# A change to a kernel

A Trainium2 kernel in raw Bass. Each change is traced through the code before it is run; then its result is given, and at the end why.

## The inputs

From the reference program:

~~~python
kernel_name = 'mk_adaln_d1_jaxref_r8_8c77eb'
~~~

The reference program's inputs, by name, type and shape:

~~~text
L0_attn_x: float32 [4, 512, 128]
L0_attn_Wd_q_w: float32 [128, 64]
L0_attn_Wd_q_b: float32 [64]
L0_attn_Wu_q_w: float32 [64, 128]
L0_attn_Wu_q_b: float32 [128]
L0_attn_Wq_r_w: float32 [64, 128]
L0_attn_Wq_r_b: float32 [128]
L0_attn_Wk_r_w: float32 [128, 128]
L0_attn_Wk_r_b: float32 [128]
L0_attn_Wd_kv_w: float32 [128, 64]
L0_attn_Wd_kv_b: float32 [64]
L0_attn_Wu_k_w: float32 [64, 128]
L0_attn_Wu_k_b: float32 [128]
L0_attn_Wu_v_w: float32 [64, 128]
L0_attn_Wu_v_b: float32 [128]
L0_attn_Wo_w: float32 [128, 128]
L0_attn_Wo_b: float32 [128]
L0_ffn_Wqkv: float32 [6, 128, 3072]
L0_ffn_q_scale: float32 [6, 64]
L0_ffn_k_scale: float32 [6, 64]
L0_ffn_Wo: float32 [6, 1024, 128]
L0_ffn_ln_g: float32 [6, 128]
L0_ffn_ln_b: float32 [6, 128]
L0_ffn_W1: float32 [6, 128, 682]
L0_ffn_b1: float32 [6, 682]
L0_ffn_W2: float32 [6, 341, 128]
L0_ffn_b2: float32 [6, 128]
L0_c: float32 [4, 128]
L0_wmod: float32 [128, 768]
~~~

## The kernel

This version passes the check below. Parts that the changes do not touch are left out, as marked.

~~~python
import itertools
from contextlib import ExitStack
import numpy as np
import concourse.bass as bass
from concourse import mybir
F32 = mybir.dt.float32
F32R = mybir.dt.float32r
BF16 = mybir.dt.bfloat16
ALU = mybir.AluOpType
ACT = mybir.ActivationFunctionType
AX_X = mybir.AxisListType.X
AX_XY = mybir.AxisListType.XY
P = 128
B, T, D = 4, 512, 128
TT = T // P
AH, AD = 16, 8
AQ = 64
AG = 4
NG = AH // AG
DEPTH, H, DH, WIN = 6, 16, 64, 32
INNER = H * DH
HP = H // 2
NWIN = T // WIN
DI = int(D * 4 * 2 / 3)
DI_CHUNKS = [(c, min(P, DI - c)) for c in range(0, DI, P)]
NC = len(DI_CHUNKS)
EPS = 1e-5
NEG = -1e30
GT = 4
WCH = INNER // 2
NRAW, NSWAP, NSQ = 4, 4, 4
SC = 32
HU = H // 2
MU = HU // 2
UT = 2 * MU
LT = 2 * B * UT
LB = 2 * B * TT
NT = DEPTH * LT
NB = DEPTH * LB
LAG = GT + 4
BATCH = 2 * TT
VEC = {}
# ... lines 43 to 50 left out
NVEC = len(VEC)
class Once:
    def __init__(self, engine):
        self.engine, self.passed = engine, {}
    def wait_ge(self, sem, value):
        if value > self.passed.get(sem.name, 0):
            self.passed[sem.name] = value
            self.engine.wait_ge(sem, value)
class Ring:
    def __init__(self, banks, filled, emptied):
        self.banks, self.filled, self.emptied = banks, filled, emptied
        self.turn, self.order, self.by, self.nth, self.counts = {}, [], {}, {}, {}
    def take(self, by, *step):
        self.turn[step] = len(self.order)
        self.order.append(step)
        self.counts[by] = self.nth[step] = self.counts.get(by, 0) + 1
        self.by[step] = by
    def bank(self, *step):
        return self.banks[self.turn[step] % len(self.banks)]
    def fills(self, *step):
        return self.filled
    def empties(self, *step):
        return self.emptied[self.by[step]]
    def full(self, *step):
        return self.filled, self.turn[step] + 1
    def empty(self, *step):
        return self.empties(*step), self.nth[step]
    def free(self, *step):
        k = self.turn[step] - len(self.banks)
        return self.empty(*self.order[k]) if k >= 0 else (self.filled, 0)
def order_a():
    steps = [("mod",)]
# ... lines 83 to 97 left out
    def maxima(b, g):
        for t in range(TT):
            for h in range(g * AG, g * AG + AG):
                steps.append(("maxima", b, h, t))
                yield
    def finish(b):
        for step in (("oT", b), ("proj", b), ("norm2", b)):
            steps.append(step)
            yield
        steps.append(("rT", b))
    for _ in prepare(0):
        pass
    for _ in maxima(0, 0):
# ... lines 111 to 145 left out
        for _ in later:
            pass
        finishing = finish(b)
    for _ in finishing:
        pass
    return steps
def tile(n):
    i, n = divmod(n, LT)
    k, j = divmod(n, UT)
    return i, k // 2, k % 2, j // MU, (k % 2) * MU + j % MU
def where(n):
    i, n = divmod(n, LB)
    k, t = divmod(n, TT)
    return i, k // 2, k % 2, t
FIRST = tuple((0, kind, half) for kind, half in ((0, 0), (1, 0), (0, 1), (1, 1), ("v", 0), ("v", 1), ("w1", 0),
                                                 ("w1", 1)))
def order_b():
    steps = [("split", *FIRST[0]), ("load", *FIRST[2]), ("split", *FIRST[1]), ("load", *FIRST[3])]
    steps += [("load_wo", 0, 0), ("load_wo", 0, 1), ("load_w2", 0), ("shift_parts", 0)]
    side = {}
    def at(n, *step):
        side.setdefault(n, []).append(step)
    for i in range(DEPTH):
# ... lines 169 to 182 left out
        for half in range(2):
# ... lines 184 to 191 left out
            m = n + 1 + 3 + NC + half
            at(m, "load", i + 1, "w1", half)
            at(m + 1, "split", i + 1, "w1", half)
        at(n + 2 + 3 + NC, "load_w2", i + 1)
    def project():
        for n in range(NT + LAG):
            if n % GT == 0 and 1 <= n <= NT:
                steps.append(("square_sums", n // GT - 1))
            if n >= LAG:
                steps.append(("scale", n - LAG))
            if n % GT == 3 and GT < n <= NT + 3:
                steps.append(("norm_parts", n // GT - 1))
            if (n + 1) % (2 * UT) == 0 and n + 1 < NT:
                steps.append(("shift_parts", (n + 1) // (2 * UT)))
            if n < NT:
                steps.append(("heads", n))
            if n % 2 == 0 and 4 <= n < NT + 4:
                steps.append(("rotate", n - 4))
                steps.append(("rotate", n - 3))
            if n % 2 == 1 and n < NT:
                steps.append(("swap", n - 1))
            if n % GT == 1 and GT < n <= NT + 1:
                steps.append(("norms", n // GT - 1))
            if n % GT == 3 and GT < n <= NT + 3:
                steps.append(("norm_rows", n // GT - 1))
            yield
    def aside(n):
        steps.extend(side.pop(n, []))
    def attention():
        steps.append(("values", 0))
        steps.append(("scores", 0))
        steps.append(("sums", 0))
        for n in range(NB):
            yield
            steps.append(("blocks", n))
            steps.append(("move", n))
            if n + 1 < NB:
                steps.append(("scores", n + 1))
            aside(n - 0.5)
            yield
            if n + 1 < NB:
                steps.append(("values", n + 1))
                steps.append(("sums", n + 1))
            if n:
                steps.append(("product", n - 1))
            steps.append(("apply", n))
            aside(n)
        steps.append(("product", NB - 1))
    projecting = project()
    for n in range(2 * UT + 1):
        next(projecting)
        k = 2 + n // 2
        if n % 2 == 0 and k < len(FIRST):
            steps.append(("split", *FIRST[k]))
            if k + 2 < len(FIRST):
                steps.append(("load", *FIRST[k + 2]))
    for _ in attention():
        next(projecting, None)
    for n in sorted(side):
        aside(n)
    return steps
def build(nc, a, out):
    ctx = ExitStack()
    sem = lambda name: ctx.enter_context(nc.semaphore(name))
    def sb(scope, name, shape, dt=F32):
        return scope.enter_context(nc.sbuf_tensor(name, shape, dt))
    psum = ctx.enter_context(nc.psum_tensor("psum", [P, 8, 512], F32))
    bank = lambda i: psum[:, i, :]
    def ring(name, banks):
        return Ring([bank(i) for i in banks], sem(f"s_{name}_filled"),
                    {by: sem(f"s_{name}_emptied_{by}") for by in ("dve", "act")})
    ident = sb(ctx, "ident", [P, P])
    vecs = sb(ctx, "vecs", [P, NVEC])
    xT = sb(ctx, "xT", [P, B, T])
    rT = sb(ctx, "rT", [P, B, T])
    mod = sb(ctx, "mod", [P, 6, B])
    stats = sb(ctx, "stats", [P, TT, 6])
# ... lines 269 to 272 left out
    xn = sb(ctx, "xn", [P, TT, P])
    vec = lambda key, n=P: vecs[0:n, VEC[key]:VEC[key] + 1]
    xn_all = xn[:, :, :].rearrange("p t d -> p (t d)")
    sa = ExitStack()
# ... lines 277 to 322 left out
    wo = sb(ctx, "wo", [P, HP, D])
# ... lines 324 to 328 left out
    raw = sb(ctx, "raw", [P, NRAW, T])
    swapped = sb(ctx, "swapped", [P, NSWAP, T])
# ... lines 331 to 345 left out
    sdiff = sb(ctx, "sdiff", [P, HU, 2 * WIN])
    px = sb(ctx, "px", [P, 2, HU, WIN])
    pt = sb(ctx, "pt", [P, 2, HU, WIN])
    pxT = sb(ctx, "pxT", [P, 2, 2, HU, WIN])
# ... lines 350 to 374 left out
    s_mod = sem("s_mod_op")
    s_stats, s_mv, s_std, s_rstd, s_xn = (sem(f"s_{n}") for n in ("stats", "mv", "std", "rstd", "xn"))
    s_qk = sem("s_qk")
    s_hi = sem("s_hi")
# ... lines 379 to 385 left out
    def before(plan, kind, step):
        return sum(s[0] == kind for s in plan[:plan.index(step)])
    maxima_before = {s: [t for t in plan_a[:plan_a.index(s)] if t[0] == "maxima"][-1] for s in plan_a
                     if s[0] == "spread"}
# ... lines 390 to 397 left out
    for step in plan_b:
        if step[0] in ("values", "apply", "token_major", "feature_major", "gate", "write_out"):
            bank_b.take("act", *step)
        if step[0] in ("product", "up", "down"):
# ... lines 402 to 408 left out
        if step[0] == "split":
            splits.append(step[1:])
    s_cb = sem("s_constants_b_loaded")
    s_wraw = [sem("s_wraw0_loaded"), sem("s_wraw1_loaded")]
    s_wo = [sem("s_wo0_loaded"), sem("s_wo1_loaded")]
    s_w2 = sem("s_w2_loaded")
    s_fill_p, s_fill_d = sem("s_fills_pool"), sem("s_fills_dve")
    s_split_d, s_split_p = sem("s_split_dve"), sem("s_split_pool")
    s_xhi, s_xlo = sem("s_xs_hi"), sem("s_xs_lo")
    s_heads, s_raw, s_sq, s_cos = sem("s_heads"), sem("s_raw"), sem("s_sq"), sem("s_cos")
    s_swap = [sem(f"s_swap{k}") for k in range(NSWAP // 2)]
    s_sin, s_rot = sem("s_sin"), sem("s_rotated")
    s_ssum, s_nsq, s_ln, s_y0 = sem("s_square_sums"), sem("s_nsq"), sem("s_ln"), sem("s_rnorm_guess")
    s_newton, s_parts = sem("s_rnorm_op"), sem("s_rn_parts")
    s_scb, s_smax, s_sdiff, s_px = sem("s_scores"), sem("s_smax"), sem("s_sdiff"), sem("s_px")
    s_sum, s_pn, s_pt, s_pxT = sem("s_prob_sums"), sem("s_pn"), sem("s_pt"), [sem("s_pxT_even"), sem("s_pxT_odd")]
    s_v0z = sem("s_v0_zeros")
    s_v0 = [sem("s_v0_even"), sem("s_v0_odd")]
    s_rd = sem("s_rd")
    s_xs = sem("s_xs")
    s_statsb, s_mvb, s_var, s_rstdb, s_nmr, s_xnb = (sem(f"s_{n}_b") for n in ("stats", "mv", "var", "rstd", "nmr", "xn"))
    s_hn, s_hhi, s_hlo = sem("s_hn"), sem("s_hn_hi"), sem("s_hn_lo")
    s_y = sem("s_y")
    s_out = sem("s_out")
    NFIRST = len(FIRST)
    def split_done(i, kind, half):
        k = splits.index((i, kind, half))
        return (s_split_d, 2 * k + 2) if k < NFIRST else (s_split_p, 2 * (k - NFIRST) + 2)
    def split_begun(i, kind, half):
        s, n = split_done(i, kind, half)
        return s, n - 1
    def raw_loaded(i, kind, half):
        k = loads.index((i, kind, half))
        return s_wraw[k % 2], 16 * (k // 2 + 1)
    def v0_loaded(n):
        return s_v0[n % 2], 16 * sum(1 if m % TT == 0 else 2 for m in range(n % 2, n + 1, 2))
    def last_heads(i, which, half):
        return i * LT + (B - 1) * 2 * UT + half * UT + which * MU + MU - 1
    def last_unit(i, half):
        return i * LB + (B - 1) * BATCH + half * TT + TT - 1
    def scaled_tile(n, j):
        return (n // TT) * UT + MU + j
    def tensor(engine):
        pe = Once(engine)
        def transpose_tiles(into, src):
            for t in range(TT):
                m = engine.transpose(into[:, t * P:(t + 1) * P], src(t), ident[:, :])
            return m
        def mm3(into, lhs, rhs):
            engine.matmul(into, lhs[0], rhs[0], start=True, stop=False)
            engine.matmul(into, lhs[0], rhs[1], start=False, stop=False)
            return engine.matmul(into, lhs[1], rhs[0], start=False, stop=True)
        pe.wait_ge(s_const, 32)
        for step in plan_a:
            kind, *k = step
            if bank_a.turn.get(step) is not None:
                bk, fills = bank_a.bank(*step), bank_a.fills(*step)
            if kind == "mod":
# ... lines 467 to 471 left out
            elif kind == "xT":
                pe.wait_ge(s_x, 48)
                pe.wait_ge(*bank_a.free(*step))
                transpose_tiles(bk, lambda t: x0[:, k[0] * TT + t, :]).then_inc(fills, 1)
            elif kind == "hT":
                pe.wait_ge(s_xn, TT * nth_a["norm", k[0]] + (TT - 1) * before(plan_a, "norm2", ("norm", k[0])))
                pe.wait_ge(*bank_a.free(*step))
                transpose_tiles(bk, lambda t: xn[:, t, :]).then_inc(fills, 1)
            elif kind == "ct":
                b, n = k
# ... lines 482 to 485 left out
            elif kind == "rope":
# ... lines 487 to 491 left out
                pe.wait_ge(*bank_a.free(*step))
                engine.matmul(bk, w, src[:, :], start=True, stop=True).then_inc(fills, 1)
            elif kind == "v":
                pe.wait_ge(*bank_a.free(*step))
# ... lines 496 to 543 left out
            elif kind == "divide":
                b, g = k
                pe.wait_ge(s_sums, nth_a["sums", b, g])
                pe.wait_ge(*bank_a.free(*step))
                transpose_tiles(bk, lambda t: oG[:, t * P:(t + 1) * P]).then_inc(fills, 1)
            elif kind == "oT":
                pe.wait_ge(*bank_a.empty("divide", k[0], NG - 1))
                pe.wait_ge(*bank_a.free(*step))
                transpose_tiles(bk, lambda t: otok[:, t, :, :].rearrange("p h d -> p (h d)")).then_inc(fills, 1)
            elif kind == "proj":
                pe.wait_ge(*bank_a.empty("oT", k[0]))
                pe.wait_ge(*bank_a.free(*step))
                engine.matmul(bk, wo_a[:, :], oT[:, :], start=True, stop=True).then_inc(fills, 1)
            elif kind == "norm2":
                pe.wait_ge(s_x1, k[0] + 1)
                pe.wait_ge(*bank_a.free(*step))
                transpose_tiles(bk, lambda t: xT[:, k[0], t * P:(t + 1) * P]).then_inc(fills, 1)
            elif kind == "rT":
                pe.wait_ge(*bank_a.empty("norm2", k[0]))
                pe.wait_ge(*bank_a.free(*step))
                transpose_tiles(bk, lambda t: xn[:, t, :]).then_inc(fills, 1)
        pe.wait_ge(*end_a)
        pe.wait_ge(s_cb, 64)
        for step in plan_b:
# ... lines 568 to 587 left out
            elif kind == "norms":
# ... lines 589 to 591 left out
                pe.wait_ge(*bank_n.free(*step))
                transpose_tiles(into, lambda t: nsq[:, t * P:(t + 1) * P]).then_inc(bank_n.fills(*step), 1)
            elif kind == "norm_rows":
                g, = k
# ... lines 596 to 608 left out
            elif kind == "scores":
# ... lines 610 to 615 left out
                for j in range(MU):
                    pe.wait_ge(*bank_n.empty("scale", scaled_tile(n, j)))
                    for s_ in range(2):
                        for w_ in range(2):
                            win, m_ = 4 * t + 2 * w_ + s_, half * MU + j
                            last = j == MU - 1 and s_ == 1 and w_ == 1
                            m = engine.matmul(bank(4)[64 * w_:64 * w_ + 64, (j * 2 + s_) * 64:][:, 0:64],
                                              qz[:, m_, win, :, :].rearrange("p h q -> p (h q)"),
                                              kT[:, m_, win * WIN:(win + 2) * WIN], start=False, stop=last,
                                              skip_group_check=True)
                m.then_inc(s_scb, 1)
            elif kind == "values":
                n, = k
                i, b, half, t = where(n)
                pe.wait_ge(*split_done(i, "v", half))
                pe.wait_ge(*bank_b.free(*step))
                mm3(bk, [p_[:, b % 2, WIN + t * P:WIN + (t + 1) * P] for p_ in (xs_hi, xs_lo)],
                    [w_[:, half, :] for w_ in (wv_hi, wv_lo)]).then_inc(fills, 1)
            elif kind == "apply":
                n, = k
                pe.wait_ge(s_pxT[n % 2], 128 * (n // 2 + 1))
                pe.wait_ge(s_v0z, n // TT + 1)
                pe.wait_ge(*v0_loaded(n))
                pe.wait_ge(*bank_b.empty("values", n))
                pe.wait_ge(*bank_b.free(*step))
                for j in range(MU):
                    for s_ in range(2):
                        for hp in range(2):
                            m = engine.matmul(bk[64 * hp:64 * hp + 64, (2 * j + s_) * 64:(2 * j + s_) * 64 + 64],
                                              (v1 if s_ else v0)[:, n % 2, 2 * j + hp, :], pxT[:, hp, :, 2 * j + s_, :],
                                              start=True, stop=True)
                m.then_inc(fills, 1)
            elif kind == "product":
                n, = k
                i, b, half, t = where(n)
                pe.wait_ge(*bank_b.empty("apply", n))
                pe.wait_ge(s_wo[half], 16 * (i + 1))
                pe.wait_ge(*bank_b.free(*step))
                for j in range(MU):
                    m = engine.matmul(bk[:, 0:P], wo[:, half * MU + j, :], onT[:, j, :], start=j == 0, stop=j == MU - 1)
                m.then_inc(fills, 1)
            elif kind == "token_major":
                f, = k
                pe.wait_ge(s_xs, 2 * (f + 1))
                pe.wait_ge(*bank_b.free(*step))
                transpose_tiles(bk, lambda t: xs[:, t * P:(t + 1) * P]).then_inc(fills, 1)
            elif kind == "feature_major":
                f, = k
                pe.wait_ge(s_xnb, f + 1)
                pe.wait_ge(*bank_b.free(*step))
                transpose_tiles(bk, lambda t: xn[:, t, :]).then_inc(fills, 1)
            elif kind in ("gate", "up"):
                f, c = k
                c0, n = DI_CHUNKS[c]
                c0 += DI if kind == "gate" else 0
                pe.wait_ge(s_hlo, f + 1)
                pe.wait_ge(*split_done(f // B, "w1", 0))
                pe.wait_ge(*split_done(f // B, "w1", 1))
                pe.wait_ge(*bank_b.free(*step))
                mm3(bk[0:n, :], (w1_hi[:, c0:c0 + n], w1_lo[:, c0:c0 + n]), (hn_hi[:, :], hn_lo[:, :])).then_inc(fills, 1)
# ... lines 676 to 682 left out
                    m = engine.matmul(bk, w2[0:n, c, :], hid[0:n, c, :], start=c == 0, stop=c == NC - 1)
                m.then_inc(fills, 1)
            elif kind == "write_out":
                b, = k
                pe.wait_ge(s_y, b + 1)
                pe.wait_ge(*bank_b.free(*step))
                transpose_tiles(bk, lambda t: xT[:, b, t * P:(t + 1) * P]).then_inc(fills, 1)
    halves = ((slice(0, 64), 0), (slice(64, P), 1))
    mod_made = (s_mod, 8)
    def last_norm(step):
        norms = [s for s in plan_a[:plan_a.index(step)] if s[0] in ("norm", "norm2")]
        return (("hT" if norms[-1][0] == "norm" else "rT"), norms[-1][1]) if norms else None
    def norms_to(step):
        return sum(s[0] in ("norm", "norm2") for s in plan_a[:plan_a.index(step) + 1])
    def swapped_in(n):
        return s_swap[n // 2 % 2], 64 * (n // 4 + 1)
    def vector(engine):
        dve = Once(engine)
        def normalise(step, src):
            n = norms_to(step)
            if last_norm(step):
                dve.wait_ge(*bank_a.full(*last_norm(step)))
            for t in range(TT):
                engine.bn_stats(stats[:, t, :], src(t)).then_inc(s_stats, 1)
            dve.wait_ge(s_stats, TT * n)
            for t in range(TT):
                engine.bn_aggr(mv[:, t, :], stats[:, t, :]).then_inc(s_mv, 1)
            dve.wait_ge(s_std, n)
            engine.reciprocal(rstd[:, :], rstd[:, :]).then_inc(s_rstd, 1)
            dve.wait_ge(s_rstd, n)
            for t in range(TT):
                m = engine.tensor_scalar(xn[:, t, :], src(t), mv[:, t, 0:1], rstd[:, t:t + 1], ALU.subtract, ALU.mult)
                if t < TT - 1:
                    m.then_inc(s_xn, 1)
            return m
        dve.wait_ge(s_const, 32)
        for step in plan_a:
            kind, *k = step
            if bank_a.turn.get(step) is not None:
                bk, empties = bank_a.bank(*step), bank_a.empties(*step)
            if kind == "mod":
# ... lines 724 to 744 left out
            elif kind == "norm":
                normalise(step, lambda t: x0[:, k[0] * TT + t, :]).then_inc(s_xn, 1)
            elif kind == "rope":
                b, n, j = k
# ... lines 749 to 818 left out
            elif kind == "norm2":
                dve.wait_ge(*bank_a.full(*step))
                normalise(step, lambda t: bk[:, t * P:(t + 1) * P]).then_inc(empties, 1)
        dve.wait_ge(*end_a)
        engine.memset(qz[:, :, :, :, :], 0.0).then_inc(s_fill_d, 1)
        engine.memset(pxT[:, :, :, :, :], 0.0).then_inc(s_fill_d, 1)
        for step in plan_b:
            kind, *k = step
            if step in bank_b.turn:
                bk, empties = bank_b.bank(*step), bank_b.empties(*step)
            if kind == "split":
                if splits.index(step[1:]) < NFIRST:
                    hi_, lo_ = w_parts[k[1]](k[2])
                    w_ = w_raw[:, loads.index(step[1:]) % 2, 0:hi_.shape[1]]
                    dve.wait_ge(*raw_loaded(*k))
                    engine.tensor_copy(hi_, w_).then_inc(s_split_d, 1)
                    dve.wait_ge(*split_begun(*k))
                    engine.tensor_tensor(lo_, w_, hi_.bitcast(F32), ALU.subtract).then_inc(s_split_d, 1)
            elif kind == "shift_parts":
                f, = k
                for j, (rows, late) in enumerate(halves):
                    hi_, lo_ = (w_[rows, f % 2, WIN + late:] for w_ in (xs_hi, xs_lo))
                    dve.wait_ge(s_xhi, 2 * f + j + 1)
                    engine.tensor_tensor(lo_, rT[rows, f % B, 0:T - late], hi_.bitcast(F32), ALU.subtract).then_inc(s_xlo, 1)
            elif kind == "heads":
                n, = k
# ... lines 845 to 860 left out
            elif kind == "scale":
                n, = k
                _, _, half, which, m_ = tile(n)
                slot, nb, r_ = n % (2 * GT), bank_n.bank(*step), n // (2 * UT)
                dve.wait_ge(s_fill_d, 1)
                dve.wait_ge(s_rot, n + 1)
                dve.wait_ge(s_scb, (r_ - 1) * BATCH + half * TT + TT)
                dve.wait_ge(*bank_n.full(*step))
                if which == 0:
                    for hp in range(2):
                        s_ = slice(64 * hp, 64 * hp + 64)
                        m = engine.tensor_tensor(qz[s_, m_, :, hp, :], u[s_, slot, :].rearrange("p (w q) -> p w q", q=WIN),
                                                 nb[s_, :].rearrange("p (w q) -> p w q", q=WIN), ALU.mult)
                    m.then_inc(bank_n.empties(*step), 1)
                else:
                    engine.tensor_tensor(kT[:, m_, WIN:], u[:, slot, :], nb, ALU.mult).then_inc(bank_n.empties(*step), 1)
            elif kind == "scores":
                n, = k
                sv = bank(4).rearrange("p (k j) -> p k j", j=2 * WIN)
                mb = smax[:, :].rearrange("p (k o) -> p k o", o=1).broadcast_to([P, HU, 2 * WIN])
                dve.wait_ge(s_scb, n + 1)
                engine.tensor_reduce(smax[:, :], sv, AX_X, ALU.max).then_inc(s_smax, 1)
                dve.wait_ge(s_smax, n + 1)
                dve.wait_ge(s_px, n)
                engine.tensor_tensor(sdiff[:, :, :], sv, mb, ALU.subtract).then_inc(s_sdiff, 1)
            elif kind == "sums":
                n, = k
                dve.wait_ge(s_px, n + 1)
                engine.tensor_reduce(rd[:, :], px[:, :, :, :].rearrange("p b k j -> p k b j"), AX_XY, ALU.add).then_inc(s_sum, 1)
                dve.wait_ge(s_sum, n + 1)
                engine.reciprocal(rd[:, :], rd[:, :]).then_inc(s_rd, 1)
            elif kind == "blocks":
                n, = k
                if n:
                    dve.wait_ge(s_pxT[(n - 1) % 2], 128 * ((n - 1) // 2 + 1))
                dve.wait_ge(s_pn, n + 1)
                engine.transpose(pt[:, :, :, :].rearrange("p b k q -> p (b k q)"),
                                 px[:, :, :, :].rearrange("p b k q -> p (b k q)")).then_inc(s_pt, 1)
            elif kind == "product":
                n, = k
                i, b, half, t = where(n)
                r_ = rT[:, b, t * P:(t + 1) * P].rearrange("p (w s q) -> p w s q", w=2, s=2)
                if half:
                    dve.wait_ge(*bank_b.empty("product", n - TT))
                dve.wait_ge(*bank_b.full(*step))
                engine.tensor_tensor(r_, bk[:, 0:P].rearrange("p (s w q) -> p w s q", w=2, s=2), r_,
                                     ALU.add).then_inc(empties, 1)
            elif kind == "statistics":
                f, = k
                dve.wait_ge(s_xnb, f)
# ... lines 911 to 935 left out
            elif kind == "write_out":
                b, = k
                dve.wait_ge(*bank_b.empty("down", (DEPTH - 1) * B + b))
                engine.scalar_tensor_tensor(out=xT[:, b, :], in0=rT[:, b, :], scalar=mod[:, 5, b:b + 1], in1=xT[:, b, :],
                                            op0=ALU.mult, op1=ALU.add).then_inc(s_y, 1)
    def scalar(engine):
        act = Once(engine)
        act.wait_ge(s_const, 32)
        for step in plan_a:
# ... lines 945 to 947 left out
            if kind == "mod":
                act.wait_ge(s_x, 48)
                engine.activation(sig[:, :], cT[:, :], ACT.Exp, scale=-1.0).then_inc(s_sig, 1)
            elif kind == "xT":
                act.wait_ge(*bank_a.full(*step))
# ... lines 953 to 1006 left out
        for step in plan_b:
            kind, *k = step
            if step in bank_b.turn:
                bk, empties = bank_b.bank(*step), bank_b.empties(*step)
            if kind == "shift_parts":
# ... lines 1012 to 1015 left out
                if f >= B:
                    act.wait_ge(*bank_b.empty("down", f - B))
                for rows, late in halves:
                    engine.copy(xs_hi[rows, f % 2, WIN + late:], rT[rows, f % B, 0:T - late]).then_inc(s_xhi, 1)
            elif kind == "heads":
                n, = k
                i, _, _, which, _ = tile(n)
                if n >= NRAW:
                    act.wait_ge(*swapped_in(n - NRAW))
                act.wait_ge(s_heads, n + 1)
                engine.mul(raw[:, n % NRAW, :], bank(n % 2), vec(("ks" if which else "qs", i))).then_inc(s_raw, 1)
                act.wait_ge(s_ssum, (n - NSQ) // GT + 1)
                engine.activation(sq[:, n % NSQ, :], bank(n % 2), ACT.Square).then_inc(s_sq, 1)
# ... lines 1029 to 1034 left out
            elif kind == "norms":
                g, = k
                act.wait_ge(*bank_n.empty(*step))
                engine.activation(rn_y, rn_x, ACT.Ln).then_inc(s_ln, 1)
                act.wait_ge(s_ln, g + 1)
                engine.activation(rn_y, rn_y, ACT.Exp, scale=-0.5).then_inc(s_y0, 1)
            elif kind == "norm_rows":
                g, = k
                if g >= 2:
                    act.wait_ge(*bank_n.full("scale", (g - 2) * GT + GT - 1))
                act.wait_ge(*bank_n.full(*step))
                engine.copy(rnT[:, g % 2, :], bank_n.bank(*step)[0:4 * GT, :]).then_inc(bank_n.empties(*step), 1)
            elif kind == "scores":
                n, = k
                act.wait_ge(s_pt, n)
                act.wait_ge(s_sdiff, n + 1)
                engine.activation(px[:, :, :, :].rearrange("p b k j -> p k b j"),
                                  sdiff[:, :, :].rearrange("p k (b j) -> p k b j", b=2), ACT.Exp,
                                  scale=8.0).then_inc(s_px, 1)
            elif kind == "values":
                n, = k
                act.wait_ge(s_fill_p, 8)
                if n:
                    act.wait_ge(*v0_loaded(n - 1))
                if n >= 2:
                    act.wait_ge(*bank_b.full("apply", n - 2))
                act.wait_ge(*bank_b.full(*step))
                engine.copy(v1[:, n % 2, :, :], bk.rearrange("p (h d) -> p h d", d=DH)).then_inc(empties, 1)
            elif kind == "apply":
                n, = k
                if n:
                    act.wait_ge(*bank_b.full("product", n - 1))
                act.wait_ge(*bank_b.full(*step))
                engine.copy(onT[:, :, :].rearrange("p k c -> p (k c)"), bk).then_inc(empties, 1)
            elif kind == "shifted":
# ... lines 1070 to 1074 left out
                engine.copy(xs[64:P, 0:1], zeroc[64:P, :])
                for rows, late in halves:
                    engine.copy(xs[rows, late:], rT[rows, f % B, 0:T - late]).then_inc(s_xs, 1)
            elif kind == "token_major":
                f, = k
                if f:
                    act.wait_ge(*bank_b.full("feature_major", f - 1))
                act.wait_ge(s_out, 16 * (f - (DEPTH - 1) * B))
                act.wait_ge(*bank_b.full(*step))
                engine.copy(xn_all, bk).then_inc(empties, 1)
# ... lines 1085 to 1109 left out
            elif kind == "write_out":
                b, = k
                act.wait_ge(*bank_b.full("feature_major", (DEPTH - 1) * B + b))
                act.wait_ge(*bank_b.full(*step))
                engine.copy(xn_all, bk).then_inc(empties, 1)
    def gpsimd(engine):
# ... lines 1116 to 1133 left out
        for step in plan_b:
            kind, *k = step
            if kind == "split":
                if splits.index(step[1:]) >= NFIRST:
# ... lines 1138 to 1145 left out
                    else:
                        pool.wait_ge(s_heads, last_heads(i - 1, w, half) + 1)
                    engine.tensor_copy(hi_, w_).then_inc(s_split_p, 1)
                    pool.wait_ge(*split_begun(*k))
                    engine.tensor_tensor(lo_, w_, hi_.bitcast(F32), ALU.subtract).then_inc(s_split_p, 1)
            elif kind == "sums":
                n, = k
                pool.wait_ge(s_rd, n + 1)
                r_ = rd[:, :].rearrange("p (b k j) -> p b k j", b=1, j=1).broadcast_to([P, 2, HU, WIN])
                engine.tensor_tensor(px[:, :, :, :], px[:, :, :, :], r_, ALU.mult).then_inc(s_pn, 1)
            elif kind == "rotate":
                n, = k
# ... lines 1158 to 1162 left out
                pool.wait_ge(s_cos, n + 1)
                engine.tensor_tensor(u[:, slot, :], u[:, slot, :], swapped[:, s_, :], ALU.add).then_inc(s_rot, 1)
            elif kind == "norm_parts":
                g, = k
# ... lines 1167 to 1177 left out
                if g:
                    pool.wait_ge(*bank_n.full("norm_rows", g - 1))
                engine.tensor_copy(r_hi.bitcast(F32R), r_).then_inc(s_newton, 1)
                pool.wait_ge(s_newton, 5 * g + 5)
                engine.tensor_tensor(r_lo, r_, r_hi, ALU.subtract).then_inc(s_parts, 1)
            elif kind == "values":
                n, = k
                if n % TT == 0:
                    if n >= 2:
                        pool.wait_ge(*bank_b.full("apply", n - 2))
                    engine.memset(v0[0:WIN, n % 2, :, :], 0.0).then_inc(s_v0z, 1)
            elif kind == "statistics":
# ... lines 1190 to 1198 left out
    def sync(engine):
        sp = Once(engine)
        def load(i, w, half):
            k_ = loads.index((i, w, half))
            src = a["w1"][i, :, half * DI:(half + 1) * DI] if w == "w1" else \
                a["wqkv"][i, :, (2 if w == "v" else w) * INNER + half * WCH:][:, 0:WCH]
            if k_ >= 2:
                sp.wait_ge(*split_done(*loads[k_ - 2]))
            engine.dma_start(w_raw[:, k_ % 2, 0:src.shape[1]], src).then_inc(s_wraw[k_ % 2], 16)
        engine.dma_start(ident[:, :], a["ident"]).then_inc(s_const, 16)
        engine.dma_start(vecs[:, :], a["vecs"]).then_inc(s_const, 16)
# ... lines 1210 to 1225 left out
        engine.dma_start(lam[:, :], a["lam"]).then_inc(s_a, 16)
        sp.wait_ge(*end_a)
        load(*FIRST[0])
        load(*FIRST[1])
# ... lines 1230 to 1233 left out
        for step in plan_b:
# ... lines 1235 to 1237 left out
            elif kind == "load_wo":
                i, half = k
                if i:
                    sp.wait_ge(*bank_b.full("product", last_unit(i - 1, half)))
                engine.dma_start(wo[:, half * HP // 2:(half + 1) * HP // 2, :],
                                 a["wo"][i, half * WCH:(half + 1) * WCH].rearrange("(m p) d -> p m d", p=P)
                                 ).then_inc(s_wo[half], 16)
            elif kind == "load_w2":
                i, = k
                if i:
                    sp.wait_ge(*bank_b.full("down", i * B - 1))
                for c, (c0, n) in enumerate(DI_CHUNKS):
                    engine.dma_start(w2[0:n, c, :], a["w2"][i, c0:c0 + n, :]).then_inc(s_w2, 16)
            elif kind == "swap":
                n, = k
                r_, s_ = n % NRAW, n % NSWAP
                sp.wait_ge(s_raw, n + 2)
                sp.wait_ge(s_rot, n - 2)
                for hp in range(2):
                    for half in range(2):
                        f, t_ = 64 * hp + 32 * half, 64 * hp + 32 * (1 - half)
                        engine.dma_start(swapped[t_:t_ + 32, s_:s_ + 2, :],
                                         raw[f:f + 32, r_:r_ + 2, :]).then_inc(s_swap[s_ // 2], 16)
            elif kind == "move":
                n, = k
                if n:
                    sp.wait_ge(*bank_b.full("apply", n - 1))
                else:
                    sp.wait_ge(s_fill_d, 2)
                sp.wait_ge(s_pt, n + 1)
                for w_ in range(2):
                    for hp in range(2):
                        for kb in range(2):
                            f, t_ = 64 * w_ + 32 * hp, 64 * w_ + 32 * kb
                            engine.dma_start(pxT[t_:t_ + 32, hp, w_, :, :],
                                             pt[f:f + 32, kb, :, :]).then_inc(s_pxT[n % 2], 16)
            elif kind == "values":
                n, = k
                now, last = v1[:, n % 2, :, :], v1[:, 1 - n % 2, :, :]
                if n >= 2:
                    sp.wait_ge(*bank_b.full("apply", n - 2))
                if n % TT:
                    sp.wait_ge(*bank_b.empty("values", n - 1))
                    engine.dma_start(v0[0:WIN, n % 2, :, :], last[P - WIN:P, :, :]).then_inc(s_v0[n % 2], 16)
                sp.wait_ge(*bank_b.empty("values", n))
                engine.dma_start(v0[WIN:P, n % 2, :, :], now[0:P - WIN, :, :]).then_inc(s_v0[n % 2], 16)
            elif kind == "write_out":
                b, = k
                sp.wait_ge(*bank_b.empty(*step))
                engine.dma_start(out[b].rearrange("(t p) d -> p t d", p=P), xn[:, :, :]).then_inc(s_out, 16)
        sp.wait_ge(s_out, 16 * B)
    block = ctx.enter_context(nc.Block())
    block.tensor(tensor)
# ... lines 1291 to 1295 left out
def constants():
    f = np.float32
    c = {"ident": np.eye(P, dtype=f)}
    pos = np.arange(T, dtype=f)[:, None]
    ids = np.arange(D // 2, dtype=f)
    theta = (f(10000.0) ** (f(-2.0) * ids) / f(D // 2)).astype(f)
    r = (pos * theta[None, :]).astype(f)
    c["ropec"] = np.ascontiguousarray(np.repeat(np.cos(r), 2, axis=1).T)
    sgn = np.where(np.arange(D) % 2 == 0, -1, 1).astype(f)
    c["ropes"] = np.ascontiguousarray(np.repeat(np.sin(r), 2, axis=1).T * sgn[:, None])
    selg, msel, onesc = np.zeros((P, NG, P), f), np.zeros((AH, NG, P), f), np.zeros((P, 1), f)
    lam = np.zeros((P, 2), f)
    for g in range(NG):
        for h in range(AG):
            for k in range(3):
                for d in range(AD):
                    selg[(AG * g + h) * AD + d, g, 32 * h + AD * k + d] = 1
            msel[AG * g + h, g, 32 * h + 3 * AD] = 1
    for h in range(AG):
        onesc[32 * h + 3 * AD, 0] = lam[32 * h + 3 * AD, 1] = 1
        lam[32 * h + 2 * AD:32 * h + 3 * AD, 0] = -1
        lam[32 * h + AD:32 * h + 2 * AD, 1] = -1
    c.update(selg=selg, msel=msel, onesc=onesc, lam=lam)
    half = np.arange(0, DH, 2, dtype=f)
    inv_freq = (f(1.0) / f(10000.0) ** (half / f(DH))).astype(f)
    t = np.arange(T, dtype=f)
    fr = (t[:, None] * inv_freq[None, :]).astype(f)
    fr = np.concatenate([fr, fr], -1)
    base = ((half + f(0.4 * DH)) / f(1.4 * DH)).astype(f)
    power = ((t - T // 2) / f(WIN // 2)).astype(f)
    sc = (base[None, :] ** power[:, None]).astype(f)
    sc = np.concatenate([sc, sc], -1)
    inv = (f(1.0) / sc).astype(f)
    s2 = np.where(np.arange(DH) < DH // 2, -1, 1).astype(f)
    two = lambda z: np.tile(z.astype(f).T, (2, 1))
    c["tabs"] = np.ascontiguousarray(np.stack([two(np.cos(fr) * sc), two(np.sin(fr) * sc * s2),
                                               two(np.cos(fr) * inv), two(np.sin(fr) * inv * s2)], axis=1))
    pairsel = np.zeros((P, SC), f)
    pairsel[0:64, 0] = 1
    pairsel[64:, 1] = 1
    c["pairsel"] = pairsel
    selr = np.zeros((16, 4, P), f)
    for k in range(4):
        for hp in range(2):
            for part in range(2):
                selr[8 * part + 2 * k + hp, k, 64 * hp:64 * hp + 64] = 1
    c["selr"] = selr
    q, j = np.arange(WIN)[:, None], np.arange(2 * WIN)[None, :]
    ok = (j >= q) & (j <= q + WIN)
    masks = np.zeros((P, 2, 4, 2, 2 * WIN), f)
    masks[:] = np.where(np.tile(ok, (4, 1)), 0.0, NEG)[:, None, None, None, :]
    masks[0:64, 1, :, 0, 0:WIN] = NEG
    c["masks"] = masks.reshape(P, 2, 512)
    return c
def kernel(**inputs):
    import concourse.bacc as bacc
    from concourse.bass_utils import run_bass_kernel_spmd
    x = {k.replace("L0_", ""): np.ascontiguousarray(v) for k, v in inputs.items()}
    pair = np.arange(D).reshape(-1, 2)[:, ::-1].reshape(-1)
    half = np.arange(DH).reshape(2, -1)[::-1].reshape(-1)
    arrays = constants()
    vecs = np.zeros((P, NVEC), np.float32)
    def put(key, v):
        vecs[0:len(v), VEC[key]] = v
    put("bq_c", x["attn_Wu_q_b"])
    put("bq_r", x["attn_Wq_r_b"])
    put("bq_s", x["attn_Wq_r_b"][pair])
    put("bk_c", x["attn_Wu_k_b"])
    put("bk_r", x["attn_Wk_r_b"])
    put("bk_s", x["attn_Wk_r_b"][pair])
    put("b_o", x["attn_Wo_b"])
    put("b_dq", x["attn_Wd_q_b"])
    put("b_dkv", x["attn_Wd_kv_b"])
    for i in range(DEPTH):
        for key, v in (("qs", x["ffn_q_scale"][i]), ("ks", x["ffn_k_scale"][i])):
            put((key, i), np.concatenate([v, v]))
        put(("g", i), x["ffn_ln_g"][i])
        put(("b", i), x["ffn_ln_b"][i])
        put(("b2", i), x["ffn_b2"][i])
        for c, (c0, n) in enumerate(DI_CHUNKS):
            put(("b1a", i, c), x["ffn_b1"][i, c0:c0 + n])
            put(("b1g", i, c), x["ffn_b1"][i, DI + c0:DI + c0 + n])
    arrays.update(
        vecs=vecs, x=x["attn_x"], cT=np.ascontiguousarray(x["c"].T), wmod=x["wmod"], wdq=x["attn_Wd_q_w"],
        wdkv=x["attn_Wd_kv_w"],
        wq3=np.stack([x["attn_Wu_q_w"], x["attn_Wq_r_w"], x["attn_Wq_r_w"][:, pair]]),
        wuk=x["attn_Wu_k_w"], wk2=np.stack([x["attn_Wk_r_w"], x["attn_Wk_r_w"][:, pair]]),
        wuv=x["attn_Wu_v_w"], wo_a=x["attn_Wo_w"], bv=x["attn_Wu_v_b"],
        wqkv=x["ffn_Wqkv"], wo=x["ffn_Wo"], w1=x["ffn_W1"],
        w2=x["ffn_W2"])
    nc = bacc.Bacc("TRN2", target_bir_lowering=False, num_devices=1)
    aps = {n: nc.dram_tensor(f"in_{n}", v.shape, mybir.dt.from_np(v.dtype), kind="ExternalInput").ap()
           for n, v in arrays.items()}
    out = nc.dram_tensor("out_x", (B, T, D), F32, kind="ExternalOutput").ap()
    build(nc, aps, out)
    r = run_bass_kernel_spmd(nc, [{f"in_{n}": v for n, v in arrays.items()}], core_ids=[0])
    return r.results[0]["out_x"]
~~~

## The check

Each version is built for the chip and then run in the instruction-level simulator with its race detector on. The run must end, and the outputs must be finite and agree with the reference within bounds. A version can fail by a data race, a semaphore race, a deadlock, NaN or inf, wrong values, a read of memory that it has not written, or a refusal by the build. The simulator fills memory that was never written with NaN and refuses most reads of bytes that still belong to an earlier tile.

## Change 1, to the kernel above

~~~diff
--- before.py
+++ after.py
@@ -227,15 +227,18 @@
             steps.append(("move", n))
             if n + 1 < NB:
                 steps.append(("scores", n + 1))
+            if n:
+                steps.append(("apply", n - 1))
             aside(n - 0.5)
             yield
+            steps.append(("fetch", n))
             if n + 1 < NB:
                 steps.append(("values", n + 1))
                 steps.append(("sums", n + 1))
             if n:
                 steps.append(("product", n - 1))
-            steps.append(("apply", n))
             aside(n)
+        steps.append(("apply", NB - 1))
         steps.append(("product", NB - 1))
     projecting = project()
     for n in range(2 * UT + 1):
@@ -250,7 +253,7 @@
     for n in sorted(side):
         aside(n)
     return steps
-def build(nc, a, out):
+def build(nc, a, scratch, out):
     ctx = ExitStack()
     sem = lambda name: ctx.enter_context(nc.semaphore(name))
     def sb(scope, name, shape, dt=F32):
@@ -421,7 +424,8 @@
     s_ssum, s_nsq, s_ln, s_y0 = sem("s_square_sums"), sem("s_nsq"), sem("s_ln"), sem("s_rnorm_guess")
     s_newton, s_parts = sem("s_rnorm_op"), sem("s_rn_parts")
     s_scb, s_smax, s_sdiff, s_px = sem("s_scores"), sem("s_smax"), sem("s_sdiff"), sem("s_px")
-    s_sum, s_pn, s_pt, s_pxT = sem("s_prob_sums"), sem("s_pn"), sem("s_pt"), [sem("s_pxT_even"), sem("s_pxT_odd")]
+    s_sum, s_pn, s_pt = sem("s_prob_sums"), sem("s_pn"), sem("s_pt")
+    s_moved, s_pxT = ([sem(f"s_{n}_{k}") for k in ("even", "odd")] for n in ("moved", "pxT"))
     s_v0z = sem("s_v0_zeros")
     s_v0 = [sem("s_v0_even"), sem("s_v0_odd")]
     s_rd = sem("s_rd")
@@ -633,7 +637,7 @@
                     [w_[:, half, :] for w_ in (wv_hi, wv_lo)]).then_inc(fills, 1)
             elif kind == "apply":
                 n, = k
-                pe.wait_ge(s_pxT[n % 2], 128 * (n // 2 + 1))
+                pe.wait_ge(s_pxT[n % 2], 32 * (n // 2 + 1))
                 pe.wait_ge(s_v0z, n // TT + 1)
                 pe.wait_ge(*v0_loaded(n))
                 pe.wait_ge(*bank_b.empty("values", n))
@@ -695,7 +699,7 @@
     def norms_to(step):
         return sum(s[0] in ("norm", "norm2") for s in plan_a[:plan_a.index(step) + 1])
     def swapped_in(n):
-        return s_swap[n // 2 % 2], 64 * (n // 4 + 1)
+        return s_swap[n // 2 % 2], 32 * (n // 4 + 1)
     def vector(engine):
         dve = Once(engine)
         def normalise(step, src):
@@ -892,7 +896,7 @@
             elif kind == "blocks":
                 n, = k
                 if n:
-                    dve.wait_ge(s_pxT[(n - 1) % 2], 128 * ((n - 1) // 2 + 1))
+                    dve.wait_ge(s_moved[(n - 1) % 2], 16 * ((n - 1) // 2 + 1))
                 dve.wait_ge(s_pn, n + 1)
                 engine.transpose(pt[:, :, :, :].rearrange("p b k q -> p (b k q)"),
                                  px[:, :, :, :].rearrange("p b k q -> p (b k q)")).then_inc(s_pt, 1)
@@ -1049,7 +1053,7 @@
                 act.wait_ge(s_pt, n)
                 act.wait_ge(s_sdiff, n + 1)
                 engine.activation(px[:, :, :, :].rearrange("p b k j -> p k b j"),
-                                  sdiff[:, :, :].rearrange("p k (b j) -> p k b j", b=2), ACT.Exp,
+                                  sdiff[:, :, :].rearrange("p k (j b) -> p k b j", b=2), ACT.Exp,
                                   scale=8.0).then_inc(s_px, 1)
             elif kind == "values":
                 n, = k
@@ -1253,24 +1257,25 @@
                 r_, s_ = n % NRAW, n % NSWAP
                 sp.wait_ge(s_raw, n + 2)
                 sp.wait_ge(s_rot, n - 2)
-                for hp in range(2):
-                    for half in range(2):
-                        f, t_ = 64 * hp + 32 * half, 64 * hp + 32 * (1 - half)
-                        engine.dma_start(swapped[t_:t_ + 32, s_:s_ + 2, :],
-                                         raw[f:f + 32, r_:r_ + 2, :]).then_inc(s_swap[s_ // 2], 16)
+                for odd in range(2):
+                    engine.dma_start(swapped[1 - odd::2, s_:s_ + 2, :], raw[odd::2, r_:r_ + 2, :]).then_inc(s_swap[s_ // 2], 16)
             elif kind == "move":
+                n, = k
+                if n >= 2:
+                    sp.wait_ge(s_pxT[n % 2], 32 * (n // 2))
+                sp.wait_ge(s_pt, n + 1)
+                engine.dma_start(scratch[n % 2], pt[:, :, :, :].rearrange("p b k q -> p (b k q)")).then_inc(s_moved[n % 2], 16)
+            elif kind == "fetch":
                 n, = k
                 if n:
                     sp.wait_ge(*bank_b.full("apply", n - 1))
                 else:
                     sp.wait_ge(s_fill_d, 2)
-                sp.wait_ge(s_pt, n + 1)
+                sp.wait_ge(s_moved[n % 2], 16 * (n // 2 + 1))
                 for w_ in range(2):
-                    for hp in range(2):
-                        for kb in range(2):
-                            f, t_ = 64 * w_ + 32 * hp, 64 * w_ + 32 * kb
-                            engine.dma_start(pxT[t_:t_ + 32, hp, w_, :, :],
-                                             pt[f:f + 32, kb, :, :]).then_inc(s_pxT[n % 2], 16)
+                    src = scratch[n % 2, 64 * w_:64 * w_ + 64, :].rearrange("(h c) (b x) -> (c b) h x", h=2, b=2)
+                    engine.dma_start(pxT[64 * w_:64 * w_ + 64, :, w_, :, :].rearrange("p h k q -> p h (k q)"),
+                                     src).then_inc(s_pxT[n % 2], 16)
             elif kind == "values":
                 n, = k
                 now, last = v1[:, n % 2, :, :], v1[:, 1 - n % 2, :, :]
@@ -1327,7 +1332,7 @@
     sc = np.concatenate([sc, sc], -1)
     inv = (f(1.0) / sc).astype(f)
     s2 = np.where(np.arange(DH) < DH // 2, -1, 1).astype(f)
-    two = lambda z: np.tile(z.astype(f).T, (2, 1))
+    two = lambda z: np.tile(z.astype(f).T[np.arange(DH).reshape(2, -1).T.reshape(-1)], (2, 1))
     c["tabs"] = np.ascontiguousarray(np.stack([two(np.cos(fr) * sc), two(np.sin(fr) * sc * s2),
                                                two(np.cos(fr) * inv), two(np.sin(fr) * inv * s2)], axis=1))
     pairsel = np.zeros((P, SC), f)
@@ -1352,7 +1357,9 @@
     from concourse.bass_utils import run_bass_kernel_spmd
     x = {k.replace("L0_", ""): np.ascontiguousarray(v) for k, v in inputs.items()}
     pair = np.arange(D).reshape(-1, 2)[:, ::-1].reshape(-1)
-    half = np.arange(DH).reshape(2, -1)[::-1].reshape(-1)
+    turn = np.arange(DH).reshape(2, -1).T.reshape(-1)
+    wqkv = x["ffn_Wqkv"].reshape(DEPTH, D, 3 * H, DH)
+    wqkv = np.concatenate([wqkv[:, :, :2 * H][..., turn], wqkv[:, :, 2 * H:]], axis=2).reshape(DEPTH, D, 3 * INNER)
     arrays = constants()
     vecs = np.zeros((P, NVEC), np.float32)
     def put(key, v):
@@ -1368,7 +1375,7 @@
     put("b_dkv", x["attn_Wd_kv_b"])
     for i in range(DEPTH):
         for key, v in (("qs", x["ffn_q_scale"][i]), ("ks", x["ffn_k_scale"][i])):
-            put((key, i), np.concatenate([v, v]))
+            put((key, i), np.concatenate([v[turn], v[turn]]))
         put(("g", i), x["ffn_ln_g"][i])
         put(("b", i), x["ffn_ln_b"][i])
         put(("b2", i), x["ffn_b2"][i])
@@ -1381,12 +1388,13 @@
         wq3=np.stack([x["attn_Wu_q_w"], x["attn_Wq_r_w"], x["attn_Wq_r_w"][:, pair]]),
         wuk=x["attn_Wu_k_w"], wk2=np.stack([x["attn_Wk_r_w"], x["attn_Wk_r_w"][:, pair]]),
         wuv=x["attn_Wu_v_w"], wo_a=x["attn_Wo_w"], bv=x["attn_Wu_v_b"],
-        wqkv=x["ffn_Wqkv"], wo=x["ffn_Wo"], w1=x["ffn_W1"],
+        wqkv=np.ascontiguousarray(wqkv), wo=x["ffn_Wo"], w1=x["ffn_W1"],
         w2=x["ffn_W2"])
     nc = bacc.Bacc("TRN2", target_bir_lowering=False, num_devices=1)
     aps = {n: nc.dram_tensor(f"in_{n}", v.shape, mybir.dt.from_np(v.dtype), kind="ExternalInput").ap()
            for n, v in arrays.items()}
     out = nc.dram_tensor("out_x", (B, T, D), F32, kind="ExternalOutput").ap()
-    build(nc, aps, out)
+    scratch = nc.dram_tensor("scratch", (2, P, 2 * HU * WIN), F32, kind="Internal").ap()
+    build(nc, aps, scratch, out)
     r = run_bass_kernel_spmd(nc, [{f"in_{n}": v for n, v in arrays.items()}], core_ids=[0])
     return r.results[0]["out_x"]
~~~

### Trace

1. The hunks in order.
 - `order_b`: `apply n-1` now sits in the first half of trip n, a `fetch n` step opens the second half, and `apply NB-1` precedes the last product.
 - `build` takes `scratch`.
 - `s_moved` gets two semaphores, and `s_pxT` keeps two.
 - Waits: apply uses 32 per use, `swapped_in` 32 per use, and `blocks` waits on `s_moved` at 16.
 - Exp reads `sdiff` as `(j b)`.
 - Swap becomes two DMAs over even and odd partitions.
 - `move` writes `pt` to DRAM, and `fetch` reads it into `pxT` with two DMAs.
 - Host side: `two`, `wqkv` and the `qs`/`ks` vectors are permuted, `half` in `kernel` goes, and an Internal tensor (2, 128, 512) appears.

2. Does the new order make any wait point at a later step? Trip n is now blocks n, move n, scores n+1, apply n-1, then fetch n, values n+1, sums n+1, product n-1.
 - Users of apply n-1: fetch n (later in the trip), values n+1 on ACT, SP and Pool (`full("apply", n - 2)` for their own n, later in the trip), and product n-1 (later).
 - Trip 0 has no apply; values 1 has n < 2, so no wait.
 - Trip 1: apply 0, fetch 1, values 2 needing apply 0, product 0.
 - Last trip, NB-1: apply NB-2, fetch NB-1, product NB-2, then apply NB-1 and product NB-1.
 Every reference points backwards.

3. Ring order. `take` walks `plan_b`, so turns follow the new order: values 0, values 1, apply 0, values 2, product 0, plus side steps. PE fills in plan order, ACT empties values and apply in plan order, and DVE empties product. `free` names `order[k]`, an earlier step, whatever the ring length (the `bank_b` creation is left out). The counters are recomputed from the plan, so none is stale.

4. Buffers between the moved steps.
 - `onT` is single: ACT apply n waits `full("product", n - 1)`. Product n-1 is in the second half of trip n and apply n is in trip n+1, so PE has issued it. PE product n waits `empty("apply", n)`.
 - `v1[n % 2]` and `v0[n % 2]` are overwritten for n+2 only after apply n is full, in trip n+1.
 - `v0_loaded(n)` for apply n comes from SP `values n`, issued in trip n-1.
 These lifetimes hold.

5. `pt` and `px`. DVE `blocks n` waits for `s_moved[(n-1)%2]` at 16*((n-1)//2+1): n=1 needs even at 16, n=2 odd at 16, n=3 even at 32. Each move adds 16 once, so that is the full completion of move n-1. The Trainium skill's "DMA: Bandwidth & Descriptors" says only the full increment shows all data landed, and this waits for exactly that. `px` is still guarded by `s_pt` in ACT.

6. `scratch[n % 2]`.
 - First write at n=0 or 1, no earlier reader. At n=2, SP waits `s_pxT[0]` at 32, both fetch-0 DMAs; at n=3 odd at 32; at n=4 even at 64. So reads finish before overwriting.
 - Fetch n waits `s_moved[n%2]` at 16*(n//2+1): fetch 0 at 16, fetch 2 at 32. The DMA write lands before the dependent read, which that page requires instead of queue order.

7. `pxT`. It is a single tensor. Fetch 0 waits `s_fill_d` at 2 (both memsets), later ones wait `full("apply", n-1)`. Apply n waits 32*(n//2+1): two DMAs of 16 each. Can different increments meet a wait? Fetch n+2 on the same parity follows apply n+1, which follows apply n's wait on in-order PE; and SP's wait in move n+2 precedes fetch n+2. For `s_moved`, move n+2 needs `s_pt` n+3, after DVE passed `blocks n+1`, and follows fetch n in SP order. Both semaphores are ordered with their waiters.

8. Could SP's longer queue deadlock? Move n needs `blocks n`, which needs `s_pn` from sums n in trip n-1. Fetch n needs PE apply n-1, which needs fetch n-1, values n-1 and earlier ring entries. PE scores n+1 stands before it and needs scale tiles from earlier projecting steps. Swaps between need `s_raw` n+2 and earlier rotations, all in prior steps. No cycle closes.

9. Key order, the main numerical question. Exp writes px[.., b, k, j] = exp(8 * sdiff[k, 2j+b]). The 32x32 transpose gives pt[64w+32h+c, b, k, q] = probability of query q, key 2c+b. The fetch source `(h c) (b x) -> (c b) h x` has c stride 512 and b stride 256, mergeable to 64 steps of 256; h strides 16384 and x counts 256. Destination partition 64w+2c+b holds key 2c+b, the true order of `v0`/`v1` rows. Shapes are [64, 2, 256] on both sides. The zeros off the w diagonal remain. Masks and maxima act on unpermuted `sv`, and the sum over both b and j is order free. The ACT source has k, b, j free dimensions at strides 64, 1, 2, all inside a partition.

10. Swap. `turn` = 0, 32, 1, 33, ...; new row 2i+h holds old row 32h+i in each head. Swapping halves becomes exchanging rows 2i and 2i+1, as `swapped[1 - odd::2]` from `raw[odd::2]` does. Is the stride legal? The partition step of two stands in dim 0, and the DMA page's restriction falls on non-leading dims; slots `s_:s_+2` are later dims inside a partition. 64 rows start at 0 or 1 and end at 127 at most. Count: two DMAs of 16 give 32 per use; tile 0 waits 32, tile 4 waits 64 on the same semaphore. The Pool wait in `rotate` is left out; `swapped_in` is the printed helper.

11. Host permutation. `wqkv` reshaped to 48 heads of 64 permutes heads 0 to 31, q and k, leaving v. Scale vectors use `v[turn]` per half, and `two` permutes rows after `s2` is multiplied in, so the sign follows the original feature: even rows get -1 and read old i+32 from the odd row. `pairsel` and `selr` are constant within each 64 rows, so norms are unchanged. Q and K share the permutation, so dot products agree. The removed `half` has no other use in `kernel`, which is fully printed; the one in `constants` is separate.

12. Weighing. No fault emerged. Hidden parts are the `rotate` waits, side placements and ring sizes; moved references all remain backwards. The riskiest new access is the DRAM round trip, closed by `sp.wait_ge(s_moved[n % 2], 16 * (n // 2 + 1))` and, for reuse, `sp.wait_ge(s_pxT[n % 2], 32 * (n // 2))`. Some residual risk lies with the stride-2 partition DMA. The forecast is a pass.

Verdict before the run: it passes the check (chance of passing: 88 in 100).

### Result

The version passed the check. It also gave the right result on a Trainium2 chip.

## Why change 1 passed

A near version failed with a semaphore race:

~~~text
SemaphoreRace: PE (I-1857) waits for semaphore $164 s_pxT_even >= 32, which can be met by SP (I-31277) (incremented it to 16), SP (I-31278) (incremented it to 32) and also by SP (I-31279) (incremented it to 48), SP (I-31280) (incremented it to 64): on hardware the wait may pass after either.
~~~

From that version to this one:

~~~diff
--- before.py
+++ after.py
@@ -1054,5 +1054,5 @@
                 act.wait_ge(s_sdiff, n + 1)
                 engine.activation(px[:, :, :, :].rearrange("p b k j -> p k b j"),
-                                  sdiff[:, :, :].rearrange("p k (b j) -> p k b j", b=2), ACT.Exp,
+                                  sdiff[:, :, :].rearrange("p k (j b) -> p k b j", b=2), ACT.Exp,
                                   scale=8.0).then_inc(s_px, 1)
             elif kind == "values":
@@ -1274,9 +1274,7 @@
                 sp.wait_ge(s_moved[n % 2], 16 * (n // 2 + 1))
                 for w_ in range(2):
-                    for kb in range(2):
-                        rows = slice(64 * w_ + 32 * kb, 64 * w_ + 32 * kb + 32)
-                        src = scratch[n % 2, 64 * w_:64 * w_ + 64, kb * HU * WIN:(kb + 1) * HU * WIN]
-                        engine.dma_start(pxT[rows, :, w_, :, :].rearrange("p h k q -> p h (k q)"),
-                                         src.rearrange("(h c) x -> c h x", h=2)).then_inc(s_pxT[n % 2], 16)
+                    src = scratch[n % 2, 64 * w_:64 * w_ + 64, :].rearrange("(h c) (b x) -> (c b) h x", h=2, b=2)
+                    engine.dma_start(pxT[64 * w_:64 * w_ + 64, :, w_, :, :].rearrange("p h k q -> p h (k q)"),
+                                     src).then_inc(s_pxT[n % 2], 16)
             elif kind == "values":
                 n, = k
~~~

The easiest place to break was the completion count of `fetch` on `s_pxT`. PE waits `pe.wait_ge(s_pxT[n % 2], 32 * (n // 2 + 1))`, and the printed loop issues one `engine.dma_start(pxT[64 * w_:64 * w_ + 64, ...` per `w_`: two DMAs of 16, so 32 per fetch. For n=0 the wait at 32 needs both.

The near version had `for kb in range(2)` inside the `w_` loop, so four DMAs and 64 per fetch, against the same wait at 32. The message shows it: increments to 16, 32, 48 and 64 from SP I-31277 to I-31280, and PE I-1857 waiting for 32. The rule comes from the message, and the Trainium skill's "DMA: Bandwidth & Descriptors" agrees: DMAs in flight on one semaphore finish independently, so 32 names no particular pair.

Merging `kb` into one DMA is only right if partition 64w+2c+b holds key 2c+b, in step with `v0`/`v1`. `(b x) -> (c b) h x` places it so, and `sdiff[:, :, :].rearrange("p k (j b) -> p k b j", b=2)` splits the keys the same way. The DRAM round trip is held by `sp.wait_ge(s_moved[n % 2], 16 * (n // 2 + 1))` before the read and `sp.wait_ge(s_pxT[n % 2], 32 * (n // 2))` before reuse.

The trace in hindsight. The forecast was right. Step 7 decided it: two DMAs of 16 meet the wait at 32, which is where the near version broke. Step 9 closed the key order.

Step 8 also holds. For a swap n, `sp.wait_ge(s_raw, n + 2)` needs heads n+1, which `project` appends just before that swap, so it is an earlier step of the plan, as the trace says. 

The result settles the doubts on the stride-2 partition DMA and the ring lengths. The `rotate` waits and side placements rested on left-out lines.

To carry over. When a change alters how many DMAs add to a semaphore per use, multiply the printed loop trips by 16 and compare with every wait on it; when it merges DMAs by interleaving partitions, check that the producer splits its index in the same order.
